# A change to a kernel

A Trainium2 kernel in raw Bass for eight cores. Each change is traced through the code before it is run; then its result is given, and at the end why.

## The inputs

From the reference program:

~~~python
kernel_name = 'mk_prb_d1_jaxref_r4_8de6b6'
~~~

The reference program's inputs, by name, type and shape, before any split over the cores:

~~~text
L0_attn_x: float32 [8, 1024, 256]
L0_attn_Wqkv_w: float32 [768, 256]
L0_attn_Wqkv_b: float32 [768]
L0_attn_gn_w: float32 [256]
L0_attn_gn_b: float32 [256]
L0_attn_out_w: float32 [256, 256]
L0_attn_out_b: float32 [256]
L0_ffn_mix_kernel: float32 [3, 256]
L0_ffn_W1: float32 [9, 256, 64]
L0_ffn_b1: float32 [9, 64]
L0_ffn_W2: float32 [9, 64, 256]
L0_ffn_b2: float32 [9, 256]
L0_ffn_Wo1: float32 [256, 64]
L0_ffn_bo1: float32 [64]
L0_ffn_Wo2: float32 [64, 9]
L0_ffn_bo2: float32 [9]
L0_ffn_gamma: float32 [256]
L0_ffn_beta: float32 [256]
~~~

## The kernel

This version passes the check below. Parts that the changes do not touch are left out, as marked.

~~~python
from contextlib import ExitStack
import concourse.bass as bass
from concourse import mybir
ALU = mybir.AluOpType
ACT = mybir.ActivationFunctionType
F32 = mybir.dt.float32
F32R = mybir.dt.float32r
BF16 = mybir.dt.bfloat16
AX_X = mybir.AxisListType.X
EPS = 1e-5
P = 128
GROUP = 4
GROUPS = 2
PAIRS = 4
TILES = 2 * PAIRS
# ... lines 16 to 18 left out
DH = 8
SPLIT_ROWS = 65
WARM = 13
def columns(E, NJ, D, DC):
    def places(parts):
        at, found = 0, {}
# ... lines 25 to 33 left out
def block_kernel(nc, x, early, late, w1, w2, attn_w, out):
    S, D = x.shape
    DC = D // P
    NJ = w2.shape[1]
    DM = NJ * P // 10
    E = NJ * P // DM - 1
# ... lines 40 to 51 left out
    with ctx:
        def sb(name, shape, dt=F32):
            return ctx.enter_context(nc.sbuf_tensor(name, shape, dt))
        def sem(name):
            return ctx.enter_context(nc.semaphore(name))
# ... lines 57 to 64 left out
        w2_last = sb("w2_last", [P, D], F32R)
        attn_w_sb = sb("attn_w_sb", [P, DC, 5 * D])
        wqkvT, wq, outwT = attn_w_sb[:, :, 0:3 * D], attn_w_sb[:, :, 3 * D:4 * D], attn_w_sb[:, :, 4 * D:5 * D]
# ... lines 68 to 74 stand in the diff
        warm_out = sb("warm_out", [P, 1])
        def part(tile, at, name):
            first, width = at[name]
            return tile[:, first:first + width]
        ident, bq_col, gnw_col, gnb_col, tap, b1_col, bo1_col = [
            part(early_sb, early_at, n) for n in ("ident", "bq", "gnw", "gnb", "tap", "b1", "bo1")]
        path_of, feature_rank, rank, part_rows, bo2, wo2, b2, rows, head_mask, head_mean, beta, out_b, gamma = [
            part(late_sb, late_at, n) for n in (
# ... lines 83 to 100 stand in the diff
        router_h = sb("router_h", [P, GROUPS, GT])
        score = sb("score", [P, GROUP, E])
        best = sb("best", [P, GROUP])
# ... lines 104 to 110 left out
        z_stats = sb("z_stats", [P, TILES, 6])
        z_mv = sb("z_mv", [P, TILES, 2])
        z_var = sb("z_var", [P, TILES])
# ... lines 114 to 128 stand in the diff
        ctx_mean, ctx_bias = ctx_cols[:, :, 0], ctx_cols[:, :, 1]
        head_avg = sb("head_avg", [P, DC])
        dev = sb("dev", [P, DC])
# ... lines 132 to 141 left out
        bank = [ctx.enter_context(nc.psum_tensor(f"ps_bank{i}", [P, 512], F32)) for i in range(8)]
        ps_t = [bank[0], bank[1]]
        ps_ffn = [bank[p % 2] for p in range(PAIRS)]
# ... lines 145 to 151 stand in the diff
        ps_value = bank[3]
        ps_bias = bank[3]
        ps_mask = bank[7]
        ps_h = [bank[i] for i in (5, 6, 0, 1, 5, 6, 5, 6, 5, 6)]
        ps_warm = bank[6]
        def before(n):
            return max((m for m in range(n) if ps_h[m] is ps_h[n]), default=None)
# ... lines 159 to 165 stand in the diff
         path_bias_ready, prep_ready) = [sem(n) for n in (
             "var_ready", "rstd_ready", "x_shift_ready", "xn_even_ready", "xn_odd_ready", "t_ready", "xnT_ready",
             "center_ready", "xm_ready", "xm_hi_ready", "xm_lo_ready", "w1_hi_ready", "w1_lo_ready",
             "w2_hi_ready", "w2_lo_ready", "w2_last_ready", "b1_ready", "bias_done", "path_bias_ready", "prep_ready")]
        (h_ready, router_ready, scores_done, choice_ready, route_done, chosen_ready, masked, hm_hi_ready,
         hm_lo_ready) = [sem(n) for n in (
             "h_ready", "router_ready", "scores_done", "choice_ready", "route_done", "chosen_ready", "masked",
             "hm_hi_ready", "hm_lo_ready")]
        (ffn_ready, z_ready, z_var_ready, z_rstd_ready, attn_ready, x_biased, combined, attn_copied, out_ready,
         late_out_ready, xnT_hi_ready,
# ... lines 176 to 189 stand in the diff
        POOL_LAST = 2
        def chunk(c):
            return slice(P * c, P * (c + 1))
        def pair(p):
            return slice(2 * p, 2 * p + 2)
        def halves(ps, n=512):
            return ps[:, 0:n].rearrange("p (c n) -> p c n", c=DC)
# ... lines 197 to 201 left out
        def _(sp):
            sp.dma_start(x_sb[:, pair(0), :], x_dram[0]).then_inc(x_in[0], 16)
            sp.dma_start(early_sb[:, :], early).then_inc(early_in, 16)
            for p in range(1, PAIRS):
                sp.dma_start(x_sb[:, pair(p), :], x_dram[p]).then_inc(x_in[p], 16)
# ... lines 207 to 210 left out
            for p in (0, 2, 1):
# ... lines 212 to 215 left out
                sp.dma_start(out_dram[p], out_sb[:, pair(p), :]).then_inc(stored, 16)
            for t in range(2):
                sp.wait_ge(late_out_ready, PAIRS - 1 - POOL_LAST + t + 1)
                sp.dma_start(out_dram[PAIRS - 1][:, t, :], out_sb[:, TILES - 2 + t, :]).then_inc(stored, 16)
            sp.wait_ge(stored, 16 * (PAIRS + 1))
        @block.gpsimd
        def _(pool):
            def x_pow(p):
                pool.wait_ge(var_ready, p + 1)
                nc.gpsimd.tensor_tensor(x_rstd[:, pair(p)], x_var[:, pair(p)], minus_half[:, :].to_broadcast([P, 2]),
                                        ALU.pow).then_inc(rstd_ready, 1)
            def w1_low(i):
                pool.wait_ge(w1_hi_ready, i + 1)
                cols = W1_PARTS[i]
                nc.gpsimd.tensor_tensor(w1_lo[:, :, cols], w1_sb[:, :, cols], w1_hi[:, :, cols].bitcast(F32),
                                        ALU.subtract).then_inc(w1_lo_ready, 1)
            def mixed_low(g, c):
                pool.wait_ge(xm_hi_ready, DC * g + c + 1)
                nc.gpsimd.tensor_tensor(xm_lo[:, g, c, :], xm[:, g, c, :], xm_hi[:, g, c, :].bitcast(F32),
                                        ALU.subtract).then_inc(xm_lo_ready, 1)
            def normalise_odd(p):
# ... lines 237 to 243 stand in the diff
                r = DM if j == LAST else P
                pool.wait_ge(hm_hi_ready, m + 1)
                nc.gpsimd.tensor_tensor(hm_lo[g][0:r, j, :], hm[0:r, m % SLOTS, :], hm_hi[g][0:r, j, :].bitcast(F32),
                                        ALU.subtract).then_inc(hm_lo_ready, 1)
            def w2_low():
                pool.wait_ge(w2_hi_ready, 1)
                nc.gpsimd.tensor_tensor(w2_lo[:, :, :], w2_sb[:, 0:LAST, :], w2_hi[:, 0:LAST, :].bitcast(F32),
                                        ALU.subtract).then_inc(w2_lo_ready, 1)
            def head_pow():
                pool.wait_ge(head_var_ready, 1)
                nc.gpsimd.tensor_tensor(head_rstd[:, :], head_var[:, :], minus_half[:, :].to_broadcast([P, DC]),
                                        ALU.pow).then_inc(head_rstd_ready, 1)
            def bias_x(p):
                pool.wait_ge(attn_row_ready, 1)
                nc.gpsimd.tensor_tensor(x_sb[:, pair(p), :], x_sb[:, pair(p), :],
                                        attn_row[:, :].rearrange("p (o n) -> p o n", o=1).to_broadcast([P, 2, D]),
                                        ALU.add).then_inc(x_biased, 1)
            def z_pow(p):
                pool.wait_ge(z_var_ready, p + 1)
                nc.gpsimd.tensor_tensor(z_rstd[:, pair(p)], z_var[:, pair(p)], minus_half[:, :].to_broadcast([P, 2]),
                                        ALU.pow).then_inc(z_rstd_ready, 1)
            def add_attention(p):
                pool.wait_ge(combined, p + 1)
                pool.wait_ge(attn_copied, p + 1)
                nc.gpsimd.tensor_tensor(out_sb[:, pair(p), :], x_sb[:, pair(p), :], attn_sb[:, p, :, :],
                                        ALU.add).then_inc(out_ready, 1)
            pool.wait_ge(half_made, 1)
# ... lines 271 to 301 left out
        def _(act):
            def w1_high(i):
# ... lines 304 to 306 left out
                nc.scalar.activation(w1_hi[:, :, cols], w1_sb[:, :, cols], ACT.Copy).then_inc(w1_hi_ready, 1)
            def w2_high():
                act.wait_ge(w2_in, 16)
                nc.scalar.activation(w2_hi[:, 0:LAST, :], w2_sb[:, 0:LAST, :], ACT.Copy)
                nc.scalar.activation(w2_hi[0:DM, LAST, :], w2_sb[0:DM, LAST, :], ACT.Copy)
                nc.scalar.activation(w2_last[:, :], w2_sb[:, LAST, :], ACT.Copy).then_inc(w2_hi_ready, 1)
            def transposed(p):
# ... lines 314 to 320 stand in the diff
                    nc.scalar.activation(xm[:, g, c, :], xnT[:, c, 1 + GT * g:1 + GT * (g + 1)], ACT.Copy,
                                         scale=tap[:, 1, c:c + 1]).then_inc(center_ready, 1)
            def mixed_high(g, c):
                act.wait_ge(xm_ready, DC * g + c + 1)
                nc.scalar.activation(xm_hi[:, g, c, :], xm[:, g, c, :], ACT.Copy).then_inc(xm_hi_ready, 1)
# ... lines 326 to 329 left out
            def choices(g):
                act.wait_ge(route_done, g + 1)
                nc.scalar.activation(chosen[:, g, :], ps_mask[:, :], ACT.Copy).then_inc(chosen_ready, 1)
            def hidden_high(m):
# ... lines 334 to 336 left out
                if j == LAST:
                    nc.scalar.activation(hm_lo[g][DM:P, j, :], hm[0:DM, m % SLOTS, :], ACT.Copy)
                nc.scalar.activation(hm_hi[g][0:r, j, :], hm[0:r, m % SLOTS, :], ACT.Copy).then_inc(hm_hi_ready, 1)
            def attention_high(g):
                act.wait_ge(xnT_ready, DC * 2 * (g + 1))
                nc.scalar.activation(xnT_hi[:, :, GT * g:GT * (g + 1)], xnT[:, :, 1 + GT * g:1 + GT * (g + 1)],
                                     ACT.Copy).then_inc(xnT_hi_ready, 1)
# ... lines 344 to 353 stand in the diff
            def copy_attention(p):
                act.wait_ge(attn_ready, p + 1)
                nc.scalar.activation(attn_sb[:, p, :, :], halves(ps_attn[p]), ACT.Copy).then_inc(attn_copied, 1)
            act.wait_ge(half_made, 1)
# ... lines 358 to 367 left out
            mixed_high(0, 1)
            center(1)
            w1_high(2)
# ... lines 371 to 389 stand in the diff
            attention_high(1)
            hidden_high(6)
            hidden_high(7)
            hidden_high(8)
            hidden_high(9)
            read(ps_chain, attn_hi[:, :, :], map_out_done, attn_hi_ready)
# ... lines 396 to 398 left out
        def _(dve):
# ... lines 400 to 404 left out
            def link(ins):
                dve.wait_ge(dve_done, done(ins))
            def x_statistics(p):
                dve.wait_ge(x_in[p], 16)
                for t in (2 * p, 2 * p + 1):
                    last = nc.vector.bn_stats(x_stats[:, t, :], x_sb[:, t, :])
                return done(last)
            def x_variance(p, after):
                dve.wait_ge(dve_done, after)
                dve.nop(nofuse=True)
                for t in (2 * p, 2 * p + 1):
                    last = nc.vector.bn_aggr(x_mv[:, t, :], x_stats[:, t, :])
                link(last)
                nc.vector.tensor_scalar(x_var[:, pair(p)], x_mv[:, pair(p), 1], EPS, None, ALU.add)\
                    .then_inc(var_ready, 1)
            def x_offset(p):
                dve.wait_ge(rstd_ready, p + 1)
                nc.vector.scalar_tensor_tensor(x_shift[:, pair(p)], x_mv[:, pair(p), 0], -1.0, x_rstd[:, pair(p)],
                                               ALU.mult, ALU.mult).then_inc(x_shift_ready, 1)
            def normalise_even(p):
# ... lines 425 to 431 stand in the diff
                for c in range(DC):
                    dve.wait_ge(center_ready, DC * g + c + 1)
                    left.append(done(nc.vector.scalar_tensor_tensor(
                        xm[:, g, c, :], xnT[:, c, GT * g:GT * (g + 1)], tap[:, 0, c:c + 1], xm[:, g, c, :],
                        ALU.mult, ALU.add)))
                dve.wait_ge(xnT_ready, DC * min(2 * g + 3, PAIRS))
                for c in range(DC):
                    dve.wait_ge(dve_done, left[c])
                    nc.vector.scalar_tensor_tensor(xm[:, g, c, :], xnT[:, c, 2 + GT * g:2 + GT * (g + 1)],
                                                   tap[:, 2, c:c + 1], xm[:, g, c, :],
                                                   ALU.mult, ALU.add).then_inc(xm_ready, 1)
            def bias_blocks():
# ... lines 444 to 454 stand in the diff
                hi, lo = slice(DM, RK), slice(RL, RL + E)
                for r in (hi, lo):
                    last = nc.vector.tensor_tensor(path_bias[r, :], ps_bias[r, 0:D], b2[r, :], ALU.add)
                link(last)
                for r in (hi, lo):
                    last = nc.vector.tensor_copy(w2_hi[r, LAST, :], path_bias[r, :])
                link(last)
                nc.vector.tensor_tensor(w2_hi[lo, LAST, :], path_bias[lo, :], w2_hi[lo, LAST, :].bitcast(F32),
                                        ALU.subtract).then_inc(path_bias_ready, 1)
            def w2_last_low():
                dve.wait_ge(w2_hi_ready, 1)
                nc.vector.tensor_tensor(w2_last[DM:P, :], w2_sb[DM:P, LAST, :], w2_last[DM:P, :].bitcast(F32),
                                        ALU.subtract).then_inc(w2_last_ready, 1)
            def choose(g):
                dve.wait_ge(scores_done, g + 1)
                link(nc.vector.tensor_tensor(score[:, :, :], ps_mask[:, 0:GROUP * E].rearrange("p (t e) -> p t e", e=E),
                                             bo2.rearrange("p (o e) -> p o e", o=1).to_broadcast([P, GROUP, E]),
                                             ALU.add))
                link(nc.vector.tensor_reduce(best[:, :], score[:, :, :], AX_X, ALU.max))
# ... lines 474 to 476 left out
                link(nc.vector.tensor_tensor(tied[:, :, :], tied[:, :, :],
                                             rank.rearrange("p (o e) -> p o e", o=1).to_broadcast([P, GROUP, E]),
                                             ALU.mult))
                nc.vector.tensor_reduce(choice[:, g, :], tied[:, :, :], AX_X, ALU.max).then_inc(choice_ready, 1)
# ... lines 481 to 484 left out
            def mask(m):
# ... lines 486 to 491 left out
                nc.vector.scalar_tensor_tensor(hm[0:r, m % SLOTS, :], chosen[0:r, g, :], feature_rank[0:r, j:j + 1],
                                               ps_h[n][0:r, :], ALU.is_equal, ALU.mult).then_inc(masked, 1)
            def attention_low(g):
                dve.wait_ge(xnT_hi_ready, g + 1)
                nc.vector.tensor_tensor(xnT_lo[:, :, GT * g:GT * (g + 1)], xnT[:, :, 1 + GT * g:1 + GT * (g + 1)],
# ... lines 497 to 531 stand in the diff
                nc.vector.tensor_copy(ctx_cols[:, :, :], ps_small[:, DC:3 * DC].rearrange("p (c n) -> p c n", n=2))\
                    .then_inc(means_ready, 1)
# ... lines 534 to 541 stand in the diff
                dve.wait_ge(avg_done, 1)
                nc.vector.tensor_copy(head_avg[:, :], ps_small[:, 3 * DC:4 * DC])
                link(nc.vector.tensor_tensor(dev[:, :], ctx_mean, ps_small[:, 3 * DC:4 * DC], ALU.subtract))
                return done(nc.vector.tensor_tensor(dev[:, :], dev[:, :], dev[:, :], ALU.mult))
            def feature_spread(after):
                dve.wait_ge(dve_done, after)
                nc.vector.scalar_tensor_tensor(second[:, :], square_sum[:, :], 1.0 / S, dev[:, :], ALU.mult,
                                               ALU.add).then_inc(second_ready, 1)
            def head_variance():
                dve.wait_ge(var_done, 1)
                nc.vector.tensor_scalar(head_var[:, :], ps_small[:, 4 * DC:5 * DC], EPS, None, ALU.add)\
                    .then_inc(head_var_ready, 1)
            def group_norm():
                dve.wait_ge(head_rstd_ready, 1)
                nc.vector.tensor_tensor(gn_shift[:, :], ctx_bias, head_avg[:, :], ALU.subtract)
                link(nc.vector.tensor_tensor(gn_scale[:, :], head_rstd[:, :], gnw_col, ALU.mult))
                dve.nop(nofuse=True)
                for c in range(DC):
                    last = nc.vector.tensor_scalar(outw_scaled[:, c, :], outwT[:, c, :], gn_scale[:, c:c + 1],
                                                   None, ALU.mult)
                last.then_inc(scaled_ready, 1)
                link(nc.vector.tensor_tensor(gn_shift[:, :], gn_shift[:, :], gn_scale[:, :], ALU.mult))
                nc.vector.tensor_tensor(gn_shift[:, :], gn_shift[:, :], gnb_col, ALU.add).then_inc(shift_ready, 1)
            def matrix_low():
                dve.wait_ge(attn_hi_ready, 1)
                nc.vector.tensor_tensor(attn_lo[:, :, :], halves(ps_chain), attn_hi[:, :, :].bitcast(F32),
                                        ALU.subtract).then_inc(attn_lo_ready, 1)
            def attention_row():
                dve.wait_ge(row_done, 1)
                nc.vector.tensor_tensor(attn_row[:, :], ps_row[:, 0:D], row_bias[:, :], ALU.add)\
                    .then_inc(attn_row_ready, 1)
            def z_rows(p):
# ... lines 574 to 580 stand in the diff
                    last = nc.vector.bn_stats(z_stats[:, 2 * p + t, :], z[:, p % 2, t, :])
                return done(last)
            def z_moments(p, after):
                dve.wait_ge(dve_done, after)
                dve.nop(nofuse=True)
                for t in range(2):
                    last = nc.vector.bn_aggr(z_mv[:, 2 * p + t, :], z_stats[:, 2 * p + t, :])
                link(last)
                nc.vector.tensor_scalar(z_var[:, pair(p)], z_mv[:, pair(p), 1], EPS, None, ALU.add)\
                    .then_inc(z_var_ready, 1)
                for t in range(2):
                    last = nc.vector.scalar_tensor_tensor(z[:, p % 2, t, :], z[:, p % 2, t, :],
                                                          z_mv[:, 2 * p + t, 0:1], gamma, ALU.subtract, ALU.mult)
                return done(last)
            def combine(p, after):
# ... lines 596 to 598 left out
                dve.nop(nofuse=True)
                for t in range(2 * p, 2 * p + 2):
                    last = nc.vector.scalar_tensor_tensor(x_sb[:, t, :], z[:, p % 2, t % 2, :], z_rstd[:, t:t + 1],
                                                          x_sb[:, t, :], ALU.mult, ALU.add)
                last.then_inc(combined, 1)
            def final(p, parts):
# ... lines 605 to 607 left out
                for t in range(0, 2, n):
                    tiles = slice(2 * p + t, 2 * p + t + n)
                    nc.vector.tensor_tensor(out_sb[:, tiles, :], halves(ps_attn[p])[:, t:t + n, :], x_sb[:, tiles, :],
# ... lines 611 to 616 stand in the diff
            after = [x_statistics(0)]
            x_variance(0, after[0])
# ... lines 619 to 630 left out
            dve.wait_ge(early_in, 16)
            nc.vector.tensor_copy(ident_bf[:, :], ident)
# ... lines 633 to 655 stand in the diff
            feature_means()
            mask(5)
# ... lines 658 to 683 left out
        def _(pe):
            mm = nc.tensor.matmul
            def split_mm(ps, parts, started=False, ended=True):
                todo = [(a, r) for lh, ll, rh, rl in parts for a, r in ((lh, rh), (lh, rl), (ll, rh))]
                for i, (a, r) in enumerate(todo):
                    last = mm(ps, a, r, start=(i == 0 and not started), stop=(i == len(todo) - 1 and ended))
                return last
            def square(ps, lhs, rhs):
                for m in range(DC):
                    for c in range(DC):
                        last = mm(ps[:, D * m:D * (m + 1)], lhs(c, m), rhs(c), start=(c == 0), stop=(c == DC - 1))
                return last
            def transposes(p):
                pe.wait_ge(xn_even_ready, p + 1)
                pe.wait_ge(xn_odd_ready, p + 1)
                if p >= 2:
                    pe.wait_ge(xnT_ready, DC * (p - 1))
                for c in range(DC):
                    for t in range(2):
                        last = nc.tensor.transpose(ps_t[p % 2][:, PT * c + P * t:PT * c + P * (t + 1)],
                                                   xn[:, 2 * p + t, chunk(c)], ident)
                last.then_inc(t_ready, 1)
# ... lines 706 to 712 stand in the diff
                        last = mm(ps_bias[at:at + E, 0:D], b1_blocks[0:r, j, :], w2_sb[0:r, j, :],
# ... lines 714 to 722 stand in the diff
                    pe.wait_ge(masked, MASKS.index(before(n)) + 1)
                elif n >= 2:
                    pe.wait_ge(xnT_ready, DC * PAIRS)
                for c in range(DC):
                    pe.wait_ge(xm_hi_ready, DC * g + c + 1)
                    mm(ps_h[n][:, :], w1_hi[:, c, chunk(j)], xm_hi[:, g, c, :], start=(c == 0), stop=False)
                    pe.wait_ge(w1_lo_ready, w1_part(j))
                    mm(ps_h[n][:, :], w1_lo[:, c, chunk(j)], xm_hi[:, g, c, :], start=False, stop=False)
            def hidden_end(n):
                g, j = ORDER[n]
                for c in range(DC):
                    pe.wait_ge(xm_lo_ready, DC * g + c + 1)
                    last = mm(ps_h[n][:, :], w1_hi[:, c, chunk(j)], xm_lo[:, g, c, :], start=False,
                              stop=(c == DC - 1))
                last.then_inc(h_ready, 1)
            def hidden(n):
                hidden_begin(n)
                hidden_end(n)
# ... lines 741 to 756 left out
            def ffn(p, t):
# ... lines 758 to 767 left out
                ps, hi, lo = ps_ffn[p][:, D * t:D * (t + 1)], hm_hi[g], hm_lo[g]
                split_mm(ps, [(hi[:, j, toks], lo[:, j, toks], w2_hi[:, j, :], w2_lo[:, j, :])
                              for j in range(LAST)], ended=False)
                mm(ps, hi[:, LAST, toks], w2_hi[:, LAST, :], start=False, stop=False)
                last = mm(ps, lo[:, LAST, toks], w2_last[:, :], start=False, stop=True)
                if t == 1:
                    last.then_inc(ffn_ready, 1)
            def attention(p):
# ... lines 776 to 782 left out
                for t in range(2):
                    toks = slice(P * (2 * p + t), P * (2 * p + t + 1))
                    last = split_mm(ps_attn[p][:, D * t:D * (t + 1)],
# ... lines 786 to 848 stand in the diff
                    last = mm(ps_small[:, DC + 2 * c:DC + 2 * (c + 1)], kv[:, c, :], q_cols[:, c, :], start=True,
# ... lines 850 to 858 stand in the diff
            def head_spread():
                pe.wait_ge(second_ready, 1)
# ... lines 861 to 866 stand in the diff
                pe.wait_ge(shift_ready, 1)
                for c in range(DC):
                    last = mm(ps_row[:, 0:D], gn_shift[:, c:c + 1].to_broadcast([P, P]), outwT[:, c, :],
                              start=(c == 0), stop=(c == DC - 1))
                last.then_inc(row_done, 1)
            pe.wait_ge(warm_made, 1)
            for _i in range(WARM):
                mm(ps_warm[:, :], warm[:, 0:P], warm[:, :], start=True, stop=True)
            pe.wait_ge(early_in, 16)
            transposes(0)
            gram_tile(0)
            transposes(1)
            gram_tile(1)
            gram_tile(2)
# ... lines 881 to 910 stand in the diff
            hidden(6)
            head_spread()
            hidden(7)
            ffn(0, 0)
            ffn(0, 1)
            hidden(8)
            hidden(9)
# ... lines 918 to 921 left out
            for p in range(2, PAIRS):
                ffn(p, 0)
                ffn(p, 1)
            for p in range(PAIRS):
                attention(p)
def kernel(**inputs):
# ... lines 928 to 932 left out
    B, S, D = a["attn_x"].shape
    E, DM = a["ffn_b1"].shape
    NJ = (E + 1) * DM // P
    LAST = NJ - 1
    DC = D // P
# ... lines 938 to 958 left out
    part_rows = np.zeros((P, 1), f)
# ... lines 960 to 971 left out
    late = packed(late_places, {
        "path_of": path_of.reshape(NJ, P, E).transpose(1, 0, 2).reshape(P, NJ * E),
        "feature_rank": as_cols(feature_rank), "rank": np.tile(np.arange(E, 0, -1, dtype=f), (P, 1)),
        "part_rows": part_rows, "bo2": np.tile(a["ffn_bo2"], (P, 1)), "wo2": at_rows(E, [(DM, a["ffn_Wo2"])]),
        "b2": at_rows(D, [(DM, a["ffn_b2"]), (DM + 32, a["ffn_b2"])]),
        "rows": np.tile(a["attn_Wqkv_b"][D:], (P, 1)), "head_mask": same_head, "head_mean": same_head / DH,
# ... lines 978 to 997 left out
~~~

## The check

Each version is built for the chip and then run in the instruction-level simulator with its race detector on. The run must end, and the outputs must be finite and agree with the reference within bounds. A version can fail by a data race, a semaphore race, a deadlock, NaN or inf, wrong values, a read of memory that it has not written, or a refusal by the build. The simulator fills memory that was never written with NaN and refuses most reads of bytes that still belong to an earlier tile. The race detector takes semaphore waits and drains, with what follows from them, as order. Queue order serves between TensorE's matmuls and transposes, except in the row-tile case below; on another engine it does not order a compute instruction's write after an earlier compute instruction's read, whatever the distance. It also counts as data races, when nothing orders them, two engines on one PSUM bank and 32-partition quadrant, reads included; two matmuls from different row tiles of one tiling mode into one bank and quadrant; and two Pool instructions in which different Q7 cores both read or both write the same 16 partitions, the cores being counted from each operand's start partition. A wait on an engine's compute instruction covers its earlier compute instructions. Most reads of SBUF or PSUM bytes last written under another tensor's name are refused, padding included.

## Change 1, to the kernel above

~~~diff
--- before.py
+++ after.py
@@ -68,7 +68,6 @@
         b1_blocks = sb("b1_blocks", [P, NJ, E])
         path_bias = sb("path_bias", [P, D])
         ident_bf = sb("ident_bf", [P, P], BF16)
-        bk_parts = sb("bk_parts", [SPLIT_ROWS, D], F32R)
         row_bias = sb("row_bias", [P, D])
         minus_half = sb("minus_half", [P, 1])
         warm = sb("warm", [P, 512], BF16)
@@ -83,18 +82,17 @@
                 "path_of", "feature_rank", "rank", "part_rows", "bo2", "wo2", "b2", "rows", "head_mask",
                 "head_mean", "beta", "out_b", "gamma")]
         tap = tap.rearrange("p (j c) -> p j c", c=DC)
-        bk_row, bv_row = rows[0:SPLIT_ROWS, 0:D], rows[0:SPLIT_ROWS, D:2 * D]
+        bk_rows, bv_rows = rows[:, 0:D], rows[:, D:2 * D]
         x_sb = sb("x_sb", [P, TILES, D])
         x_stats = sb("x_stats", [P, TILES, 6])
         x_mv = sb("x_mv", [P, TILES, 2])
         x_var = sb("x_var", [P, TILES])
         x_rstd = sb("x_rstd", [P, TILES])
         x_shift = sb("x_shift", [P, TILES])
-        xn = sb("xn", [P, TILES, D])
+        xn = sb("xn", [P, TILES, D + 1])
         xnT = sb("xnT", [P, DC, S + 2])
         xnT_hi = sb("xnT_hi", [P, DC, S], F32R)
         xnT_lo = sb("xnT_lo", [P, DC, S], F32R)
-        col_sum = sb("col_sum", [P, DC, PAIRS])
         xm = sb("xm", [P, GROUPS, DC, GT])
         xm_hi = sb("xm_hi", [P, GROUPS, DC, GT], F32R)
         xm_lo = sb("xm_lo", [P, GROUPS, DC, GT], F32R)
@@ -114,15 +112,19 @@
         z_rstd = sb("z_rstd", [P, TILES])
         out_sb = x_sb
         tok_sum = sb("tok_sum", [P, DC])
-        sum_rows = sb("sum_rows", [SPLIT_ROWS, 2, D], F32R)
-        v_row = sb("v_row", [SPLIT_ROWS, D])
-        v_parts = sb("v_parts", [SPLIT_ROWS, D], F32R)
+        minus_mean = sb("minus_mean", [P, DC])
+        sum_rows = sb("sum_rows", [P, D])
+        mean_value = sb("mean_value", [P, D])
         gram = sb("gram", [P, DC, D])
-        gram_v = sb("gram_v", [P, DC, D])
+        gram_qv = sb("gram_qv", [P, DC, 2 * DC, P + 1])
+        bk_picked = sb("bk_picked", [P, DC, P])
+        bk_col = sb("bk_col", [P, DC])
+        key_sum = sb("key_sum", [P, DC])
+        kv_full = sb("kv_full", [P, DC, P])
         kv = sb("kv", [P, DC, P])
+        query_gram = sb("query_gram", [P, DC, P])
         mapT = sb("mapT", [P, DC, D])
-        map_ = sb("map_", [P, DC, D])
-        quad = sb("quad", [P, DC, D])
+        quad = sb("quad", [P, DC, P])
         square_sum = sb("square_sum", [P, DC])
         q_cols = sb("q_cols", [P, DC, 2])
         ctx_cols = sb("ctx_cols", [P, DC, 2])
@@ -145,7 +147,10 @@
         ps_gram = bank[2]
         ps_turned = bank[4]
         ps_row = bank[2]
-        ps_map = bank[2]
+        ps_gram_qv = [bank[4], bank[2]]
+        ps_kv = bank[3]
+        ps_query = bank[4]
+        ps_quad = bank[2]
         ps_small = bank[3]
         ps_attn = [bank[2 + p % 2] for p in range(PAIRS)]
         ps_chain = bank[4]
@@ -159,7 +164,7 @@
         x_in = [sem(f"x_in{p}") for p in range(PAIRS)]
         early_in, late_in, w1_in, w2_in, attn_w_in = [
             sem(n) for n in ("early_in", "late_in", "w1_in", "w2_in", "attn_w_in")]
-        warm_made, half_made = sem("warm_made"), sem("half_made")
+        warm_made, half_made, ones_made = sem("warm_made"), sem("half_made"), sem("ones_made")
         dve_done = sem("dve_done")
         (var_ready, rstd_ready, x_shift_ready, xn_even_ready, xn_odd_ready, t_ready, xnT_ready, center_ready, xm_ready,
          xm_hi_ready, xm_lo_ready, w1_hi_ready, w1_lo_ready, w2_hi_ready, w2_lo_ready, w2_last_ready, b1_ready, bias_done,
@@ -176,14 +181,14 @@
          xnT_lo_ready) = [sem(n) for n in (
              "ffn_ready", "z_ready", "z_var_ready", "z_rstd_ready", "attn_ready", "x_biased", "combined", "attn_copied",
              "out_ready", "late_out_ready", "xnT_hi_ready", "xnT_lo_ready")]
-        (tok_sum_ready, sum_row_done, sum_parts_ready, v_row_done, v_parts_ready, gram_done,
-         gram_ready, gram_upper_ready, gram_turned, gram_v_done, gram_v_ready, kv_done, kv_ready, mapT_done, mapT_ready, map_done,
-         map_ready, q_sum_done, q_cols_ready, means_done, means_ready, quad_done, second_ready, avg_done, var_done, head_var_ready,
+        (gram_done, tok_sum_ready, spread_done, sum_rows_ready, value_done, value_ready, bk_ready,
+         gram_ready, gram_upper_ready, gram_turned, gram_qv_done, gram_qv_ready, kv_done, query_done, query_ready, kv_ready,
+         mapT_done, mapT_ready, q_cols_ready, means_done, means_ready, quad_done, second_ready, avg_done, var_done, head_var_ready,
          head_rstd_ready, shift_ready, scaled_ready, map_out_done, attn_hi_ready, attn_lo_ready, row_done,
          attn_row_ready) = [sem(n) for n in (
-             "tok_sum_ready", "sum_row_done", "sum_parts_ready", "v_row_done", "v_parts_ready", "gram_done",
-             "gram_ready", "gram_upper_ready", "gram_turned", "gram_v_done", "gram_v_ready", "kv_done", "kv_ready",
-             "mapT_done", "mapT_ready", "map_done", "map_ready", "q_sum_done", "q_cols_ready", "means_done", "means_ready", "quad_done",
+             "gram_done", "tok_sum_ready", "spread_done", "sum_rows_ready", "value_done", "value_ready", "bk_ready",
+             "gram_ready", "gram_upper_ready", "gram_turned", "gram_qv_done", "gram_qv_ready", "kv_done", "query_done",
+             "query_ready", "kv_ready", "mapT_done", "mapT_ready", "q_cols_ready", "means_done", "means_ready", "quad_done",
              "second_ready", "avg_done", "var_done", "head_var_ready", "head_rstd_ready", "shift_ready",
              "scaled_ready", "map_out_done", "attn_hi_ready", "attn_lo_ready", "row_done", "attn_row_ready")]
         stored = sem("stored")
@@ -237,7 +242,7 @@
                 pool.wait_ge(x_shift_ready, p + 1)
                 pool.nop(nofuse=True)
                 t = 2 * p + 1
-                nc.gpsimd.tensor_scalar(xn[:, t, :], x_sb[:, t, :], x_rstd[:, t:t + 1], x_shift[:, t:t + 1],
+                nc.gpsimd.tensor_scalar(xn[:, t, 0:D], x_sb[:, t, :], x_rstd[:, t:t + 1], x_shift[:, t:t + 1],
                                         ALU.mult, ALU.add).then_inc(xn_odd_ready, 1)
             def hidden_low(m):
                 g, j = ORDER[MASKS[m]]
@@ -314,7 +319,7 @@
                 act.wait_ge(t_ready, p + 1)
                 for c in range(DC):
                     nc.scalar.activation(xnT[:, c, 1 + PT * p:1 + PT * (p + 1)], ps_t[p % 2][:, PT * c:PT * (c + 1)],
-                                         ACT.Copy, accum_out=col_sum[:, c, p:p + 1]).then_inc(xnT_ready, 1)
+                                         ACT.Copy).then_inc(xnT_ready, 1)
             def center(g):
                 act.wait_ge(xnT_ready, DC * 2 * (g + 1))
                 for c in range(DC):
@@ -344,10 +349,20 @@
             def read(ps, dst, done, ready):
                 act.wait_ge(done, 1)
                 nc.scalar.activation(dst, halves(ps), ACT.Copy).then_inc(ready, 1)
-            def gram_upper():
-                act.wait_ge(gram_done, 1)
-                nc.scalar.activation(gram[:, 0, :], ps_gram[:, 0:D], ACT.Copy).then_inc(gram_upper_ready, 1)
-                nc.scalar.activation(gram[:, 1, P:D], ps_gram[:, D + P:2 * D], ACT.Copy)
+            def token_rows():
+                act.wait_ge(spread_done, 1)
+                nc.scalar.activation(sum_rows[:, :], ps_chain[:, 0:D], ACT.Copy).then_inc(sum_rows_ready, 1)
+            def gram_queries_values():
+                for m in range(DC):
+                    act.wait_ge(gram_qv_done, m + 1)
+                    nc.scalar.activation(gram_qv[:, m, :, 0:P],
+                                         ps_gram_qv[m][:, :].rearrange("p (a n) -> p a n", n=P),
+                                         ACT.Copy).then_inc(gram_qv_ready, 1)
+            def query_products():
+                act.wait_ge(query_done, 1)
+                nc.scalar.activation(query_gram[:, :, :],
+                                     ps_query[:, 0:DC * (P + 1)].rearrange("p (c n) -> p c n", n=P + 1)[:, :, 0:P],
+                                     ACT.Copy).then_inc(query_ready, 1)
             def gram_lower():
                 act.wait_ge(gram_turned, 1)
                 nc.scalar.activation(gram[:, 1, 0:P], ps_turned[:, 0:P], ACT.Copy).then_inc(gram_ready, 1)
@@ -371,19 +386,19 @@
             router(0)
             mixed_high(1, 0)
             mixed_high(1, 1)
-            gram_upper()
+            token_rows()
             choices(0)
             gram_lower()
             hidden_high(0)
             router(1)
-            read(ps_chain, gram_v[:, :, :], gram_v_done, gram_v_ready)
+            gram_queries_values()
             hidden_high(1)
             hidden_high(2)
+            query_products()
             w2_high()
             choices(1)
-            read(ps_map, map_[:, :, :], map_done, map_ready)
+            read(ps_chain, mapT[:, :, :], mapT_done, mapT_ready)
             hidden_high(3)
-            read(ps_chain, mapT[:, :, :], mapT_done, mapT_ready)
             attention_high(0)
             hidden_high(4)
             hidden_high(5)
@@ -425,7 +440,7 @@
                 dve.wait_ge(x_shift_ready, p + 1)
                 dve.nop(nofuse=True)
                 t = 2 * p
-                nc.vector.tensor_scalar(xn[:, t, :], x_sb[:, t, :], x_rstd[:, t:t + 1], x_shift[:, t:t + 1],
+                nc.vector.tensor_scalar(xn[:, t, 0:D], x_sb[:, t, :], x_rstd[:, t:t + 1], x_shift[:, t:t + 1],
                                         ALU.mult, ALU.add).then_inc(xn_even_ready, 1)
             def mix(g):
                 left = []
@@ -444,11 +459,12 @@
                 nc.vector.tensor_tensor(b1_blocks[:, :, :], path_of.rearrange("p (j e) -> p j e", e=E),
                                         b1_col.rearrange("p (j a) -> p j a", a=1).to_broadcast([P, NJ, E]),
                                         ALU.mult).then_inc(b1_ready, 1)
-            def constants():
-                link(nc.vector.tensor_scalar(bk_parts[:, :], bk_row, part_rows[0:SPLIT_ROWS, :], float(S),
-                                             ALU.mult, ALU.mult))
-                nc.vector.scalar_tensor_tensor(bk_parts[64:65, :], bk_row[64:65, :], float(S),
-                                               bk_parts[64:65, :].bitcast(F32), ALU.mult, ALU.subtract)
+            def key_bias():
+                for c in range(DC):
+                    last = nc.vector.scalar_tensor_tensor(bk_picked[:, c, :], bk_rows[:, chunk(c)], 1.0, ident, ALU.mult,
+                                                          ALU.mult, accum_out=bk_col[:, c:c + 1])
+                last.then_inc(bk_ready, 1)
+            def row_biases():
                 nc.vector.tensor_tensor(row_bias[:, :], beta, out_b, ALU.add).then_inc(prep_ready, 1)
             def path_biases():
                 dve.wait_ge(bias_done, 1)
@@ -497,35 +513,42 @@
                                         xnT_hi[:, :, GT * g:GT * (g + 1)].bitcast(F32),
                                         ALU.subtract).then_inc(xnT_lo_ready, 1)
             def token_sum():
-                dve.wait_ge(xnT_ready, DC * PAIRS)
-                nc.vector.tensor_reduce(tok_sum[:, :], col_sum[:, :, :], AX_X, ALU.add).then_inc(tok_sum_ready, 1)
-            def sum_parts():
-                dve.wait_ge(sum_row_done, 1)
-                s_row = ps_chain[:, 0:D]
-                nc.vector.tensor_scalar(sum_rows[:, 0, :], s_row[0:SPLIT_ROWS, :], part_rows[0:SPLIT_ROWS, :], None,
-                                        ALU.mult)
-                link(nc.vector.tensor_scalar(sum_rows[:, 1, :], s_row[0:SPLIT_ROWS, :], -1.0 / S, None, ALU.mult))
-                nc.vector.tensor_tensor(sum_rows[64:65, 0, :], s_row[64:65, :], sum_rows[64:65, 0, :].bitcast(F32),
-                                        ALU.subtract)
-                nc.vector.scalar_tensor_tensor(sum_rows[32:33, 1, :], s_row[32:33, :], -1.0 / S,
-                                               sum_rows[32:33, 1, :].bitcast(F32), ALU.mult,
-                                               ALU.subtract).then_inc(sum_parts_ready, 1)
-            def mean_value():
-                dve.wait_ge(v_row_done, 1)
-                link(nc.vector.scalar_tensor_tensor(v_row[:, :], ps_value[0:SPLIT_ROWS, 0:D], 1.0 / S, bv_row,
-                                                    ALU.mult, ALU.add))
-                link(nc.vector.tensor_copy(v_parts[:, :], v_row[:, :]))
-                nc.vector.tensor_tensor(v_parts[32:33, :], v_row[32:33, :], v_parts[32:33, :].bitcast(F32),
-                                        ALU.subtract).then_inc(v_parts_ready, 1)
+                dve.wait_ge(gram_done, 1)
+                sums = ps_gram[:, D:D + P + 2:P + 1]
+                nc.vector.tensor_scalar(minus_mean[:, :], sums, -1.0 / S, None, ALU.mult)
+                nc.vector.tensor_copy(tok_sum[:, :], sums).then_inc(tok_sum_ready, 1)
+                for c in range(DC):
+                    nc.vector.tensor_copy(gram_qv[:, c, :, P], ps_gram[:, D + (P + 1) * c:D + (P + 1) * c + 1]
+                                          .to_broadcast([P, 2 * DC]))
+            def centre_gram():
+                dve.wait_ge(sum_rows_ready, 1)
+                dve.nop(nofuse=True)
+                nc.vector.scalar_tensor_tensor(gram[:, 0, :], sum_rows[:, :], minus_mean[:, 0:1], ps_gram[:, 0:D],
+                                               ALU.mult, ALU.add).then_inc(gram_upper_ready, 1)
+                nc.vector.scalar_tensor_tensor(gram[:, 1, P:D], sum_rows[:, P:D], minus_mean[:, 1:2],
+                                               ps_gram[:, D + 1:D + 1 + P], ALU.mult, ALU.add).then_inc(gram_upper_ready, 1)
+            def value_mean():
+                dve.wait_ge(value_done, 1)
+                nc.vector.scalar_tensor_tensor(mean_value[:, :], ps_value[:, 0:D], 1.0 / S, bv_rows, ALU.mult,
+                                               ALU.add).then_inc(value_ready, 1)
             def head_blocks():
                 dve.wait_ge(kv_done, 1)
-                nc.vector.tensor_tensor(kv[:, :, :], halves(ps_chain, DC * P),
+                dve.wait_ge(bk_ready, 1)
+                link(nc.vector.scalar_tensor_tensor(key_sum[:, :], bk_col[:, :], float(S), ps_kv[:, P:2 * (P + 1):P + 1],
+                                                    ALU.mult, ALU.add))
+                dve.wait_ge(value_ready, 1)
+                dve.nop(nofuse=True)
+                for c in range(DC):
+                    last = nc.vector.scalar_tensor_tensor(kv_full[:, c, :], mean_value[:, chunk(c)], key_sum[:, c:c + 1],
+                                                          ps_kv[:, (P + 1) * c:(P + 1) * c + P], ALU.mult, ALU.add)
+                link(last)
+                nc.vector.tensor_tensor(kv[:, :, :], kv_full[:, :, :],
                                         head_mask.rearrange("p (o n) -> p o n", o=1).to_broadcast([P, DC, P]),
                                         ALU.mult).then_inc(kv_ready, 1)
             def query_columns():
-                dve.wait_ge(q_sum_done, 1)
+                dve.wait_ge(query_done, 1)
                 nc.vector.tensor_copy(q_cols[:, :, 1], bq_col)
-                nc.vector.scalar_tensor_tensor(q_cols[:, :, 0], ps_small[:, 0:DC], 1.0 / S, bq_col, ALU.mult,
+                nc.vector.scalar_tensor_tensor(q_cols[:, :, 0], ps_query[:, P:2 * (P + 1):P + 1], 1.0 / S, bq_col, ALU.mult,
                                                ALU.add).then_inc(q_cols_ready, 1)
             def feature_means():
                 dve.wait_ge(means_done, 1)
@@ -534,8 +557,8 @@
             def quadratic():
                 dve.wait_ge(quad_done, 1)
                 for c in range(DC):
-                    last = nc.vector.scalar_tensor_tensor(quad[:, c, :], ps_chain[:, D * c:D * (c + 1)], 1.0,
-                                                          mapT[:, c, :], ALU.mult, ALU.mult,
+                    last = nc.vector.scalar_tensor_tensor(quad[:, c, :], ps_quad[:, chunk(c)], 1.0,
+                                                          kv[:, c, :], ALU.mult, ALU.mult,
                                                           accum_out=square_sum[:, c:c + 1])
                 return done(last)
             def deviations():
@@ -574,7 +597,7 @@
                 dve.wait_ge(ffn_ready, p + 1)
                 if p >= 2:
                     dve.wait_ge(combined, p - 1)
-                nc.vector.tensor_tensor(z[:, p % 2, :, :], halves(ps_ffn[p]), xn[:, pair(p), :],
+                nc.vector.tensor_tensor(z[:, p % 2, :, :], halves(ps_ffn[p]), xn[:, pair(p), 0:D],
                                         ALU.add).then_inc(z_ready, 1)
                 dve.wait_ge(z_ready, p + 1)
                 for t in range(2):
@@ -611,6 +634,7 @@
                                             ALU.add).then_inc(late_out_ready, 1)
             nc.vector.memset(warm[:, :], 0.0).then_inc(warm_made, 1)
             nc.vector.memset(minus_half[:, :], -0.5).then_inc(half_made, 1)
+            nc.vector.memset(xn[:, :, D:D + 1], 1.0).then_inc(ones_made, 1)
             for at in (0, S + 1):
                 nc.vector.memset(xnT[:, :, at:at + 1], 0.0)
             nc.vector.memset(w2_hi[DM:P, LAST, :].bitcast(F32), 0.0)
@@ -633,23 +657,24 @@
             x_offset(3)
             normalise_even(3)
             mix(0)
+            mix(1)
             token_sum()
             dve.wait_ge(late_in, 16)
             bias_blocks()
-            constants()
-            sum_parts()
-            mix(1)
+            key_bias()
+            centre_gram()
+            value_mean()
             choose(0)
-            mean_value()
             path_rows(0)
             mask(0)
             mask(1)
             path_biases()
             mask(2)
+            row_biases()
             choose(1)
+            query_columns()
             head_blocks()
             mask(3)
-            query_columns()
             w2_last_low()
             path_rows(1)
             mask(4)
@@ -706,7 +731,7 @@
             def bias_products():
                 pe.wait_ge(b1_ready, 1)
                 pe.wait_ge(w2_in, 16)
-                pe.wait_ge(v_parts_ready, 1)
+                pe.wait_ge(value_ready, 1)
                 for j in range(NJ):
                     r = DM if j == LAST else P
                     for at in (DM, RL):
@@ -714,9 +739,16 @@
                                   start=(j == 0), stop=(j == LAST), skip_group_check=True)
                 last.then_inc(bias_done, 1)
             def gram_tile(t):
-                for c in range(DC):
-                    mm(ps_gram[:, D * c + P * c:D * (c + 1)], xn[:, t, chunk(c)], xn[:, t, P * c:D],
-                       start=(t == 0 and c == 0), stop=False, skip_group_check=True)
+                if t == 0:
+                    pe.wait_ge(ones_made, 1)
+                at = 0
+                for c in range(DC):
+                    n = D + 1 - P * c
+                    last = mm(ps_gram[:, at:at + n], xn[:, t, chunk(c)], xn[:, t, P * c:D + 1],
+                              start=(t == 0 and c == 0), stop=(t == TILES - 1 and c == DC - 1), skip_group_check=True)
+                    at += n
+                if t == TILES - 1:
+                    last.then_inc(gram_done, 1)
             def hidden_begin(n):
                 g, j = ORDER[n]
                 if before(n) is not None:
@@ -786,63 +818,49 @@
                                     [(xnT_hi[:, c, toks], xnT_lo[:, c, toks], attn_hi[:, c, :], attn_lo[:, c, :])
                                      for c in range(DC)])
                 last.then_inc(attn_ready, 1)
-            def sum_row():
+            def token_spread():
                 pe.wait_ge(tok_sum_ready, 1)
                 for c in range(DC):
-                    last = nc.tensor.transpose(ps_chain[0:SPLIT_ROWS, chunk(c)],
-                                               tok_sum[:, c:c + 1].to_broadcast([P, SPLIT_ROWS]), ident)
-                last.then_inc(sum_row_done, 1)
+                    last = nc.tensor.transpose(ps_chain[:, chunk(c)], tok_sum[:, c:c + 1].to_broadcast([P, P]), ident)
+                last.then_inc(spread_done, 1)
             def value_row():
                 pe.wait_ge(attn_w_in, 16)
                 for c in range(DC):
-                    last = mm(ps_value[0:SPLIT_ROWS, 0:D], tok_sum[:, c:c + 1].to_broadcast([P, SPLIT_ROWS]),
+                    last = mm(ps_value[:, 0:D], tok_sum[:, c:c + 1].to_broadcast([P, P]),
                               wqkvT[:, c, 2 * D:3 * D], start=(c == 0), stop=(c == DC - 1))
-                last.then_inc(v_row_done, 1)
-            def centre_gram():
-                pe.wait_ge(sum_parts_ready, 1)
-                for c in range(DC):
-                    last = mm(ps_gram[:, D * c + P * c:D * (c + 1)], sum_rows[:, 0, chunk(c)], sum_rows[:, 1, P * c:D],
-                              start=False, stop=(c == DC - 1), skip_group_check=True)
-                last.then_inc(gram_done, 1)
+                last.then_inc(value_done, 1)
             def gram_transpose():
                 pe.wait_ge(gram_upper_ready, 1)
                 nc.tensor.transpose(ps_turned[:, 0:P], gram[:, 0, P:D], ident).then_inc(gram_turned, 1)
-            def gram_values():
+            def gram_queries_values():
                 pe.wait_ge(gram_ready, 1)
-                pe.wait_ge(v_parts_ready, 1)
+                pe.wait_ge(gram_upper_ready, 2)
                 for m in range(DC):
                     for c in range(DC):
-                        mm(ps_chain[:, D * m:D * (m + 1)], gram[:, c, chunk(m)], wqkvT[:, c, 2 * D:3 * D],
-                           start=(c == 0), stop=False)
-                    last = mm(ps_chain[:, D * m:D * (m + 1)], sum_rows[:, 0, chunk(m)], v_parts[:, :], start=False,
-                              stop=True)
-                last.then_inc(gram_v_done, 1)
+                        last = mm(ps_gram_qv[m][:, :], gram[:, c, chunk(m)],
+                                  wqkvT.rearrange("p c (a n) -> p c a n", n=D)[:, c, 0:3:2, :],
+                                  start=(c == 0), stop=(c == DC - 1))
+                    last.then_inc(gram_qv_done, 1)
             def keys_values():
-                pe.wait_ge(gram_v_ready, 1)
-                pe.wait_ge(prep_ready, 1)
-                for m in range(DC):
-                    for c in range(DC):
-                        mm(ps_chain[:, chunk(m)], wqkvT[:, c, D + P * m:D + P * (m + 1)], gram_v[:, c, chunk(m)],
-                           start=(c == 0), stop=False)
-                    last = mm(ps_chain[:, chunk(m)], bk_parts[:, chunk(m)], v_parts[:, chunk(m)], start=False, stop=True)
-                last.then_inc(kv_done, 1)
-            def maps():
-                pe.wait_ge(kv_ready, 1)
-                for m in range(DC):
-                    for c in range(DC):
-                        last = mm(ps_map[:, D * m + P * c:D * m + P * (c + 1)], wq[:, c, chunk(m)], kv[:, c, :],
-                                  start=True, stop=True)
-                last.then_inc(map_done, 1)
-                for c in range(DC):
-                    last = mm(ps_chain[:, D * c:D * (c + 1)], kv[:, c, :], wq[:, c, :], start=True, stop=True)
-                last.then_inc(mapT_done, 1)
-            def query_sums():
+                pe.wait_ge(gram_qv_ready, DC)
                 pe.wait_ge(path_bias_ready, 1)
                 for m in range(DC):
                     for c in range(DC):
-                        last = mm(ps_small[:, m:m + 1], wqkvT[:, c, chunk(m)], tok_sum[:, c:c + 1], start=(c == 0),
-                                  stop=(c == DC - 1))
-                last.then_inc(q_sum_done, 1)
+                        last = mm(ps_kv[:, (P + 1) * m:(P + 1) * (m + 1)], wqkvT[:, c, D + P * m:D + P * (m + 1)],
+                                  gram_qv[:, c, DC + m, :], start=(c == 0), stop=(c == DC - 1))
+                last.then_inc(kv_done, 1)
+                for m in range(DC):
+                    for c in range(DC):
+                        last = mm(ps_query[:, (P + 1) * m:(P + 1) * (m + 1)], wqkvT[:, c, chunk(m)],
+                                  gram_qv[:, c, m, :], start=(c == 0), stop=(c == DC - 1))
+                last.then_inc(query_done, 1)
+            def maps():
+                pe.wait_ge(kv_ready, 1)
+                pe.wait_ge(q_cols_ready, 1)
+                pe.wait_ge(query_ready, 1)
+                for c in range(DC):
+                    last = mm(ps_chain[:, D * c:D * (c + 1)], kv[:, c, :], wq[:, c, :], start=True, stop=True)
+                last.then_inc(mapT_done, 1)
             def means():
                 pe.wait_ge(q_cols_ready, 1)
                 for c in range(DC):
@@ -850,9 +868,9 @@
                               stop=True)
                 last.then_inc(means_done, 1)
             def quadratic_form():
-                pe.wait_ge(map_ready, 1)
-                pe.wait_ge(mapT_ready, 1)
-                square(ps_chain, lambda c, m: map_[:, c, chunk(m)], lambda c: gram[:, c, :]).then_inc(quad_done, 1)
+                for c in range(DC):
+                    last = mm(ps_quad[:, chunk(c)], query_gram[:, c, :], kv[:, c, :], start=True, stop=True)
+                last.then_inc(quad_done, 1)
             def head_average():
                 pe.wait_ge(means_ready, 1)
                 mm(ps_small[:, 3 * DC:4 * DC], head_mean, ctx_mean, start=True, stop=True).then_inc(avg_done, 1)
@@ -861,6 +879,7 @@
                 mm(ps_small[:, 4 * DC:5 * DC], head_mean, second[:, :], start=True, stop=True).then_inc(var_done, 1)
             def output_map():
                 pe.wait_ge(scaled_ready, 1)
+                pe.wait_ge(mapT_ready, 1)
                 square(ps_chain, lambda c, m: mapT[:, c, chunk(m)], lambda c: outw_scaled[:, c, :])\
                     .then_inc(map_out_done, 1)
             def output_row():
@@ -881,30 +900,27 @@
             transposes(2)
             gram_tile(3)
             transposes(3)
-            for t in range(4, 7):
+            for t in range(4, 8):
                 gram_tile(t)
-            sum_row()
             hidden_begin(0)
-            gram_tile(7)
             hidden_begin(1)
+            token_spread()
             hidden_end(0)
             hidden_end(1)
             value_row()
             scores(0)
-            centre_gram()
             hidden(2)
             route(0)
             gram_transpose()
             hidden(3)
             bias_products()
-            gram_values()
+            gram_queries_values()
             scores(1)
             hidden(4)
             keys_values()
-            query_sums()
             route(1)
+            hidden(5)
             maps()
-            hidden(5)
             means()
             quadratic_form()
             head_average()
~~~

### Trace

1. Inventory, in diff order.
- Buffers: `bk_parts`, `col_sum`, `gram_v`, `map_`, `v_row` and `v_parts` go. `xn` grows to D+1 columns. `gram_qv`, `bk_picked`, `kv_full`, `query_gram`, `key_sum`, `bk_col`, `minus_mean` and `mean_value` are new.
- Banks: `ps_gram_qv` = banks 4 and 2, `ps_kv` = bank 3, `ps_query` = bank 4, `ps_quad` = bank 2.
- Semaphores: `ones_made`, `spread_done`, `sum_rows_ready`, `value_done`/`value_ready`, `bk_ready`, `gram_qv_done`/`gram_qv_ready` and `query_done`/`query_ready` are new; `sum_row_done`, `sum_parts_ready`, `gram_v_done`/`gram_v_ready`, `map_done`/`map_ready`, `q_sum_done` and the `v_*` ones go.
- Pool and Vector: `normalise_odd` and `normalise_even` write `xn[:, t, 0:D]`; a memset fills column D.
- ACT: `transposed` loses its accumulator; `token_rows`, `gram_queries_values` and `query_products` are added.
- Vector: `token_sum`, `centre_gram`, `value_mean`, `head_blocks`, `query_columns` and `quadratic` are rewritten, and `mix(1)` moves up.
- PE: `gram_tile` takes the ones column; the gram, key, query and map products are rewritten; `hidden(5)` goes before `maps`.

2. Column D of `xn`. Who writes it before PE reads it? `memset(xn[:, :, D:D+1], 1.0).then_inc(ones_made, 1)`, and `gram_tile(0)` runs `pe.wait_ge(ones_made, 1)`. Pool and Vector write only 0:D, and `z_rows` reads 0:D. The bytes are covered.

3. Gram columns, with D = 256. For c = 0, n = 257 and at = 0; for c = 1, n = 129 and at = 257, ending at 386, inside one 512-column bank. Only t = 0, c = 0 has `start`, which by the Trainium skill's PSUM page clears the bits of the whole bank, so c = 1 overwrites first and accumulates afterwards. Sums sit at 256 and 385; `D:D + P + 2:P + 1` is 256:386:129, giving exactly 256 and 385. The lower block is 257:385, matching `D + 1:D + 1 + P`.

4. Token chain. `token_sum` waits for `gram_done`, writes `minus_mean`, then `tok_sum` with `tok_sum_ready`, then `gram_qv[:, c, :, P]` from bank 2. PE `token_spread` writes bank 4, ACT `token_rows` reads it and increments `sum_rows_ready`, and `centre_gram` waits on that. `minus_mean` precedes `tok_sum_ready`, so the chain covers it. `centre_gram` increments `gram_upper_ready` twice. PE overwrites bank 4 with the transpose only after value 1, which follows ACT's read. This link holds.

5. Gram products. PE waits `gram_ready` ≥ 1 and `gram_upper_ready` ≥ 2, so both Vector reads of bank 2, and the earlier column copies, are finished before m = 1 writes bank 2. The moving operand takes a = 0 and a = 2 of 3, 2 × 256 = 512 columns, queries then values. ACT fills `gram_qv[:, m, :, 0:P]`, four blocks of 128. `keys_values` waits `gram_qv_ready` ≥ 2, hence banks 4 and 2 have been read.

6. Bank 3. `value_row` writes it, `value_mean` reads and increments `value_ready`, `bias_products` waits for that, `path_biases` reads, `keys_values` waits `path_bias_ready`, `head_blocks` reads after `kv_done`, and `means` comes after `kv_ready`, waited in `maps`. No overlap appears here.

7. Arithmetic. With the centred gram, K^T V = Wk Gc Wv^T + (Wk s + S bk)(Wv s / S + bv)^T, which is what `key_sum` and `mean_value` supply. `quadratic` now sums over value features for each query feature, not the reverse. Does that alter the variance? `head_mean` averages within a head, and `kv` is masked to heads, so the total per head is unchanged. The values agree.

8. Bank 4 after the query products. PE runs keys into bank 3, then queries into bank 4, ending in `last.then_inc(query_done, 1)`. Two readers follow:
- ACT: `act.wait_ge(query_done, 1)`, then `activation(query_gram..., ps_query[:, 0:DC * (P + 1)]...)` with `query_ready`.
- Vector: `dve.wait_ge(query_done, 1)`, then `tensor_copy(q_cols[:, :, 1], bq_col)` and `scalar_tensor_tensor(q_cols[:, :, 0], ps_query[:, P:2 * (P + 1):P + 1], ...)` with `q_cols_ready`.

Both touch bank 4 on all 128 partitions, so all four quadrants. The column sets differ (0..127 and 129..256 against 128 and 257), but the skill's PSUM page states that two engines on one bank and quadrant collide even at disjoint columns, ScalarE reads against VectorE reads included, and the check counts reads.

9. Does anything order the two? ACT's sequence is `hidden_high(2)`, `query_products()`, `w2_high()`. Neither printed body waits for the other: ACT has no wait on `q_cols_ready`, Vector none on `query_ready`. Could an earlier Vector wait reach past ACT's read? `choose(1)` starts with `scores_done` ≥ 2, and `scores(1)` is issued before `keys_values`, so nothing there can depend on a read that needs `query_done`. In the other direction, everything ACT waits for before `query_products` belongs to `hidden_high(2)` or earlier work, and `mask(2)` precedes `query_columns` on Vector. The bias copy ahead of the Vector read adds time but no order. `maps` waits for both `q_cols_ready` and `query_ready`; that protects the later write to bank 4 and orders neither read against the other. The pair remains unordered.

10. Does a deadlock come before this point? `query_columns` waits for `query_done`, whose PE path needs `path_bias_ready` (earlier on Vector) and `gram_qv_ready` (ACT, after `router(1)`). `mix(1)` now precedes `token_sum`, so ACT's `mixed_high(1, *)` can proceed to `token_rows`. `hidden(4)` uses bank 5 after n = 0 and waits for `mask(0)`, already issued. No cycle shows, though `router` and the head of `mask` are left out.

11. Remaining places. `ps_quad` on bank 2 follows ACT's finished read through `gram_qv_ready`. `output_map` gains the wait on `mapT_ready`, so bank 4 is free when it is overwritten. `rows` is tiled over 128 partitions, so `bk_rows` and `bv_rows` are all written.

12. Weighing. The value algebra and the PE-side bank reuse hold. The one fault is that the Scalar and Vector engines both read bank 4 once `query_done` is met, with nothing between them. It is present on every schedule by the order rules of the check, and it comes before any output exists. The forecast is a data race on that bank.

Verdict before the run: it fails with a data race (chance of passing: 5 in 100).

### Result

The version failed with a data race.

~~~text
PsumBankConflict: PSUM bank conflict (core 0): Activation READ(ps_bank4) and the earlier DVE READ(ps_bank4) both use PSUM bank 4, partitions 0-31, and nothing orders them: the earlier instruction is DVE instruction #75 and engine Activation is only synchronized with DVE instructions through #67.
Prior Instruction I-384 : DVE TensorScalarPtr out=[dt.float32@q_cols_set:[[4, 128], [2, 2]]] in=[dt.float32@ps_bank4_set+128:[[512, 128], [129, 2]], 0.0009765625, dt.float32@early_sb_set+128:[[146, 128], [1, 2]]] op0=AluOpType.mult reverse0=False op1=AluOpType.add reverse1=False apply_transpose=False is_tensor_scalar_addr=False is_scalar_tensor_tensor=True is_tensor_tensor_scan=False negate_second_output=False  update:S[q_cols_ready]++1
Current Instruction I-212 : ACT Activation wait:S[query_done]>=1 out=[dt.float32@query_gram_set:[[256, 128], [1, 256]]] in=[dt.float32@ps_bank4_set:[[512, 128], [129, 2], [1, 128]], 0, 1, 0] func=ActivationFunctionType.Copy  update:S[query_ready]++1
~~~

## Trying a fix

Steps 8 and 9 found this: DVE #75 (I-384) is the strided read in `query_columns`, and Activation I-212 is `query_products`, which knows DVE only through #67. One read must wait for the other; `query_ready` already signals that the ACT read has finished.

~~~diff
--- before.py
+++ after.py
@@ -547,5 +547,5 @@
                                         ALU.mult).then_inc(kv_ready, 1)
             def query_columns():
-                dve.wait_ge(query_done, 1)
+                dve.wait_ge(query_ready, 1)
                 nc.vector.tensor_copy(q_cols[:, :, 1], bq_col)
                 nc.vector.scalar_tensor_tensor(q_cols[:, :, 0], ps_query[:, P:2 * (P + 1):P + 1], 1.0 / S, bq_col, ALU.mult,
~~~

`query_ready` follows ACT's read and, through its own wait, PE's writes, so both hazards on bank 4 close. ACT reaches `query_products` after `hidden_high(2)`, whose `mask(2)` Vector issues before `query_columns`; `choices(1)` and the `mapT` read come later on ACT, so no printed cycle forms. The other printed handovers of banks 2, 3 and 4 pass through PE waits, except the one from ACT's `attn_hi` read of bank 4 to `matrix_low`, which Vector's own wait on `attn_hi_ready` orders. The left-out bodies and the values of code not yet reached remain the risk. Chance of passing: 86 in 100.

The patched version passed the check.

The run confirms that waiting for `query_ready` orders the two reads of bank 4 and that no deadlock or second fault follows; the patched version was not run on a chip. The patch cures the fault and keeps the whole change. It gives up the overlap of the two reads, since `query_columns`, and what follows it on Vector, now starts after ACT's copy. A wait in `query_products` for `q_cols_ready` would be another place for the order, not run here.

## Why change 1 failed

The deciding rule is in the check and in the Trainium skill's PSUM page: two engines on one bank and 32-partition quadrant must be ordered, reads included. Before the change, the query sums lay in `ps_small`, bank 3, and only Vector read them.

A chip would be exposed too: the PSUM page reports that overlapping ScalarE and VectorE reads raise `PSUM_COLLISION` and mostly return wrong data. Whether these two overlap in time on a chip is not run.

The trace in hindsight. The forecast before the first run was right, by the reported cause. Steps 8 and 9 decided it.

Step 5's "column copies, are finished" rests on the later `gram_upper_ready` increments, which do follow the copies of step 4.

Step 10 left `router` and the head of `mask` unseen; the patched version keeps those lines, so its pass settles the deadlock doubt there. Step 7's algebra is supported by that pass, since the patch changes one wait and no arithmetic, though no result for the failing version's own values is printed.

To carry over. When a change packs two results into one PSUM bank and lets ScalarE and VectorE each read its own columns in the same 32-partition quadrant, check that one read is ordered after the other, directly or through a chain of waits: disjoint columns do not separate them.
